# A change to a kernel

A Trainium2 kernel in raw Bass. Each change is traced through the code before it is run; then its result is given, and at the end why.

## The inputs

From the reference program:

~~~python
kernel_name = 'mk_conv_attn_hybrid_d4_conv_nchw256_r4_72a9dc'
~~~

The reference program's inputs, by name, type and shape:

~~~text
x: float32 [4, 64, 16, 16]
L0_conv_Wq: float32 [8, 64]
L0_conv_bq: float32 [8]
L0_conv_Wk: float32 [8, 64]
L0_conv_bk: float32 [8]
L0_conv_Wv: float32 [64, 64]
L0_conv_bv: float32 [64]
L0_conv_gamma: float32 [1]
L1_conv_gn_w: float32 [64]
L1_conv_gn_b: float32 [64]
L1_conv_w_in: float32 [64, 64]
L1_conv_w_dw: float32 [32, 1, 3, 3]
L1_conv_row_wd: float32 [32, 32]
L1_conv_row_bd: float32 [32]
L1_conv_row_wv: float32 [32, 32]
L1_conv_row_bv: float32 [32]
L1_conv_col_wd: float32 [32, 32]
L1_conv_col_bd: float32 [32]
L1_conv_col_wv: float32 [32, 32]
L1_conv_col_bv: float32 [32]
L1_conv_w_out: float32 [64, 32]
L2_attn_W: float32 [64, 64]
L2_ffn_W_gat: float32 [64, 16]
L2_ffn_att_src: float32 [4, 4]
L2_ffn_att_dst: float32 [4, 4]
L2_ffn_b_gat: float32 [16]
L2_ffn_ln_gamma: float32 [16]
L2_ffn_ln_beta: float32 [16]
L2_ffn_W1: float32 [4, 64, 128]
L2_ffn_b1: float32 [4, 128]
L2_ffn_W2: float32 [4, 128, 64]
L2_ffn_b2: float32 [4, 64]
L2_ffn_edge_index: int32 [2, 262144]
L3_attn_w_qkv: float32 [192, 64]
L3_attn_w_proj: float32 [64, 64]
L3_attn_b_proj: float32 [64]
L3_attn_rel_bias: float32 [31]
L3_ffn_gate_w: float32 [64, 16]
L3_ffn_gate_b: float32 [16]
L3_ffn_w1: float32 [16, 64, 128]
L3_ffn_w2: float32 [16, 64, 128]
L3_ffn_w3: float32 [16, 128, 64]
~~~

## The kernel

This version passes the check below. Parts that the changes do not touch are left out, as marked.

~~~python
from contextlib import ExitStack
import concourse.bass as bass
from concourse import mybir
ALU = mybir.AluOpType
ACT = mybir.ActivationFunctionType
AX = mybir.AxisListType
F32 = mybir.dt.float32
F16 = mybir.dt.float16
F32R = mybir.dt.float32r
BF16 = mybir.dt.bfloat16
I32 = mybir.dt.int32
RMAX = bass.bass_isa.ReduceOp.max
P = 128
B, C, HW = 4, 64, 16
NB = HW * HW
M = B * NB
T = M // P
HALF = M // 2
C8 = C // 8
INNER = 32
SIDE = HW // 2
PIX = SIDE * SIDE
HEADS, NEXP, HID = 4, 4, 128
GD = HEADS * NEXP
EDGES = 262144
EC = EDGES // P
NODE_BITS = 10
LAST = M - 1
KEY0 = M * M
HCH = 256
NCH = EC // HCH
STEPS = 16
BINS = 32
ROUNDS = 2
SLOTS = 8 * ROUNDS
EARLY = 4
MORE = -(-EC // SLOTS) - 1
BIG = 1e30
WS, AH, AD = 16, 8, 8
QKV = 4 * P + C
FE = 16
EPS = 1e-5
PARTS_A = [("ident", P, P), ("wqk", C + 1, 32 + C8), ("wv", C + 1, C), ("gamma", C, 1),
# ... lines 44 to 46 left out
PARTS_B = [("w_attn", C, C), ("triu", C, C), ("w_gat", C, GD), ("att_col", GD, 2), ("head_rows", GD, HEADS * P),
           ("att_row", P, 2 * GD), ("b_gat", P, GD), ("ln_gamma", P, GD), ("ln_beta", P, GD),
           ("order", P, FE), ("w1", C, NEXP * HID), ("b1", HID, NEXP), ("w2", HID, NEXP * C), ("b2", 1, NEXP * C), ("sel_uv", 40, 2 * HEADS)]
PARTS_C = [("wq_pad", P, 2 * P), ("wk_pad", P, 2 * P), ("wv3", P, C), ("w_proj", C + 1, C),
           ("window_bias", P, P), ("window_mask", P, P), ("gate", C + 1, FE), ("sel_gate", 3 * FE, FE), ("fold", P, C)]
PARTS_D = [("fw12", P, 2 * FE * HID), ("fw3", HID, FE * C)]
def width(parts):
    return sum(n for _, _, n in parts)
def columns(parts):
    at, out = 0, {}
    for name, rows, n in parts:
        out[name] = (rows, at, n)
        at += n
    return out
def build(nc, x, edges, wa, wb, wc, wd, out):
    with ExitStack() as ctx:
        def sb(name, shape, dt=F32):
            return ctx.enter_context(nc.sbuf_tensor(name, shape, dt))
        made = {}
        def S(name):
            if name not in made:
                made[name] = ctx.enter_context(nc.semaphore(name))
            return made[name]
        WA, WB = (sb(n, [P, width(p)]) for n, p in (("WA", PARTS_A), ("WB", PARTS_B)))
        shared = sb("shared", [P, 2 * EC])
        EI = shared[:, :].bitcast(I32).rearrange("p (r c) -> p r c", r=2)
        absent = shared[:, :].bitcast(BF16).rearrange("p (i m) -> p i m", i=T)
        WC = shared[:, 0:width(PARTS_C)]
        def places(*tensors):
            with ExitStack() as lot:
                return [lot.enter_context(nc.sbuf_tensor(name, [P, n], dt)) for name, n, dt in tensors]
        (FW12r,) = places(("FW12r", 2 * 2 * FE * HID, F32R))
        FW12 = FW12r[:, :].rearrange("p (k n) -> p k n", k=2)
        CT = sb("CT", [P, T, M])
        (FW3r,) = places(("FW3r", 2 * FE * C, F32R))
        FW3 = FW3r[:, :].rearrange("p (e k n) -> p e k n", e=FE, k=2)
        key = sb("key", [P, EC])
        place = {}
        for t, p in ((WA, PARTS_A), (WB, PARTS_B), (WC, PARTS_C)):
            for name, (rows, at, n) in columns(p).items():
                place[name] = t[0:rows, at:at + n]
        def W(name):
            return place[name]
        ident = W("ident")
        ps = ctx.enter_context(nc.psum_tensor("ps", [P, 8, 512], F32))
        X0 = sb("X0", [C + 1, M])
        x1 = sb("x1", [C, M])
        tok = sb("tok", [P, T, C])
        nrm = sb("nrm", [P, T, C])
        centred = sb("centred", [P, T, C])
        nrmT = sb("nrmT", [C + 1, M])
        vT = nrm
        _, FH, NR, NH, _, WQr, _, GT, _, UVr = places(("pad_f", 3584, F32), ("FHr", 4096, F32R), ("N4r", M, F32R), ("N4h", M, F32R),
                               ("pad_g", 1024, F32), ("WQr", 2 * QKV, F32R), ("pad_h", 4096 - 2 * QKV, F32), ("GTr", M, F32R),
                               ("pad_u", 6144, F32), ("UVr", M, F32R))
        big = sb("big", [P, 96 * 256], F32)
        at = CT[:, 3:5, :].rearrange("p a n -> p (a n)").rearrange("p (i m) -> p i m", i=T)
        atT = CT[:, 5:7, :].rearrange("p a n -> p (a n)").rearrange("p (b u n) -> p b u n", b=B, u=2)
        small = sb("small", [P, 1024])
        ones = sb("ones", [P, P])
        mean64 = sb("mean64", [C, C])
        halfneg = sb("halfneg", [P, T])
        iota_h = sb("iota_h", [P, M], F16)
        ident_h = sb("ident_h", [P, 384 + P + 384], BF16)
        iota_i = CT[:, 0, :].bitcast(I32)
        hi16, lo16 = shared[:, 0:M].bitcast(BF16), shared[:, M:2 * M].bitcast(BF16)
        gtmp = sb("gtmp", [P, 640])
        gates_hi = sb("gates_hi", [P, T * FE], F32R)
        selr = sb("selr", [3 * FE, FE], F32R)
        seluv = sb("seluv", [40, 2 * HEADS], F32R)
        uv_hi = sb("uv_hi", [P, 2 * HEADS * T], F32R)
        block = ctx.enter_context(nc.Block())
        def part(a, n, rows=P):
            return big[0:rows, a:a + n]
        def onehot_hist():
            n = BINS * HCH // 2
            hot = [part(SLOTS * 3 * M // 4 + k * n, n).bitcast(BF16).rearrange("p (g q) -> p g q", q=4 * BINS) for k in range(3)]
            return hot[0:2], hot[2]
        def onehot_slots():
            n = SLOTS * M // 2
            return (part(0, n).bitcast(BF16).rearrange("p (s m) -> p s m", s=SLOTS),
                    part(n, n // 2).bitcast(BF16).rearrange("p (s m) -> p s m", s=SLOTS))
        def hext():
            return L1[:, 0:T * P].rearrange("p (i h k) -> p i h k", i=T, h=HEADS)
        def hT():
            return x1[0:GD, :]
        def attw_all():
            return L1[0:GD, 1280:1280 + HEADS * P]
        def att_w(h):
            return L1[0:GD, 1280 + h * P:1280 + (h + 1) * P]
        def vrow(h):
            return part((2560, 7680)[h % 2], M)
        def zring(n):
            return part((14848, 15872, 16896, 23040)[n % 4], M)
        def ering(n):
            return part(17920 + (n % 4) * M, M)
        def wring(n):
            return part(3584 + (n % 4) * M, M)
        def gated_outputs():
            return [part(3584 + e * 512, 512).rearrange("p (i c) -> p i c", i=T) for e in range(NEXP)]
        def aggT():
            return part(9728, M)
        def hid(e):
            return part(10752 + (e % 2) * M, M) if e else shared[:, 2 * M:3 * M]
        def expert(e):
            return part(12800 + e * 512, 512)
        def q3():
            return part(0, 2 * M).rearrange("p (a n) -> p a n", a=2)
        def k3():
            return part(2 * M, 2 * M).rearrange("p (a n) -> p a n", a=2)
        def vx():
            return L1[:, :].rearrange("p (i h k) -> p i h k", i=T, h=AH)
        def weighted():
            return part(0, 2 * M).rearrange("p (a n) -> p a n", a=2)
        def wbias():
            return part(4672, P)
        def below_max(r):
            return part(4800 + (r % 2) * 2048, 2048).rearrange("p (g q n) -> p g q n", g=4, q=4)
        def negmax(r):
            return gt(16 * r, 16).rearrange("p (g q) -> p g q", g=4)
        def pT():
            return part(14848, 8192).rearrange("p (r g t a q) -> p r g t a q", r=T // 2, g=4, t=2, a=2)
        def nrm2():
            return part(8704, T * P).rearrange("p (i c) -> p i c", i=T)
        def fsil(n):
            return part((n % 3) * 512, 512)
        def fhid(n):
            return part(1536 + (n % 4) * 512, 512)
        def fhid_r(n, k):
            return FH[:, (2 * (n % 4) + k) * 512:(2 * (n % 4) + k + 1) * 512]
        def fungated(n):
            return part(16896 + (n % 3) * 512, 512)
        def gates48():
            return part(18432, T * 3 * FE).rearrange("p (i k) -> p i k", i=T)
        def facc():
            return part(18944, M)
        def tokens_r():
            return NR[:, :]
        def tokens_hi():
            return NH[:, :]
        def fw_raw():
            return part(9728, width(PARTS_D)), part(9728, 2 * FE * HID), part(9728 + 2 * FE * HID, FE * C)
        def fdiff():
            return part(23040, P)
        def fexp():
            return part(23168, P)
        def gt(a, n):
            return gtmp[:, a:a + n]
        def gat_d():
            return gt(312, 8)
        def gat_e():
            return gt(320, 8)
        def cut(a, n, rows=P):
            return small[0:rows, a:a + n]
        nmax, ssum, rsum = cut(0, 8), cut(8, 8), cut(16, 8)
        st6, mv = cut(24, 48), cut(72, 16)
        vareps, rstd = cut(88, 8), cut(96, 8)
        gmu, gdc, gA, gB = cut(104, 4, C), cut(108, 4, C), cut(112, 4, C), cut(116, 4, C)
        nbd = cut(120, 4)
        histblk, hist = cut(128, BINS), cut(160, BINS, BINS)
        keys = cut(192, SLOTS)
        dstf, srcf = cut(216, SLOTS), cut(240, SLOTS)
        rest, restall = cut(264, 1), cut(265, 1)
        bigcol = cut(266, 1)
        carrier = cut(267, 1)
        asd = cut(272, 64)
        mx = cut(336, 32)
        uv = cut(368, 64)
        as8, as2 = cut(432, 32), cut(464, 32)
        as2n = cut(496, 32)
        gate_cols = cut(528, 32)
        uvp = cut(688, T * 40).rearrange("p (i k) -> p i k", i=T)
        mv3 = cut(624, 16)
        st3 = cut(640, 48)
        keyi = sb("keyi", [P, SLOTS], I32)
        dsti, srci = sb("dsti", [P, SLOTS], I32), sb("srci", [P, SLOTS], I32)
        flag = sb("flag", [1, 1], I32)
        groups = sb("groups", [1, 1], I32)
        histrow = sb("histrow", [1, M])
        ehot = sb("ehot", [1, P])
        L1 = sb("L1", [P, 2048])
        qs, ks = L1[0:C8, 0:M], L1[0:C8, M:2 * M]
        pool_a = L1[0:C, 0:512]
        pooled = L1[0:C, 512:768]
        yp = L1[0:C, 768:1024]
        padded = L1[:, 1024:1124].rearrange("p (h w) -> p h w", h=10)
        conv = L1[:, 1124:1188].rearrange("p (h w) -> p h w", h=SIDE)
        cex = L1[:, 1188:1252]
        ysilu = L1[:, 1252:1316]
        gex = L1[:, 1316:1380]
        dE = L1[:, 1380:1508]
        vS = L1[:, 1508:1636]
        sa = L1[:, 0:256].rearrange("p (s r n) -> p s r n", s=2, r=2)
        sbv = L1[:, 256:512].rearrange("p (s r n) -> p s r n", s=2, r=2)
        so = L1[:, 512:768].rearrange("p (s r n) -> p s r n", s=2, r=2)
        ysum, ycol = L1[:, 1636:1700], L1[:, 1700:1764]
        ymix = L1[:, 1764:1828]
        Z = L1[0:PIX, 768:1024].rearrange("p (b c) -> p b c", b=B)
        Gm = L1[0:C, 0:256]
        Pm = L1[0:C, 256:512]
        Wm = L1[0:C, 512:576]
        def chain(eng, name):
            count = [0]
            def link(ins):
                count[0] += 1
                ins.then_inc(S(name), 1)
                eng.wait_ge(S(name), count[0])
                return ins
            return link
        def bank(b, n=512, rows=P):
            return ps[0:rows, b, 0:n]
        def bank2(b, rows=P):
            return ps[0:rows, b:b + 2, :].rearrange("p a n -> p (a n)")
        def expert_bank(e):
            return 6 + e % 2 if e else 4
        def weigh(eng, n):
            eng.wait_ge(S("e"), n + 1)
            if n >= 4:
                eng.wait_ge(S("w_used"), n - 3)
            if n % 2:
                return nc.gpsimd.tensor_tensor(wring(n), ering(n), CT[:, n % T, :], ALU.mult)
            return nc.vector.scalar_tensor_tensor(out=wring(n), in0=ering(n), scalar=1.0, in1=CT[:, n % T, :], op0=ALU.min,
                                                  op1=ALU.mult)
        CONSTANTS = ("x_ones", "nrmT_ones", "mean64", "halfneg", "ones", "iota", "bigcol", "ehot0", "ehot")
        def made_until(name):
            return CONSTANTS.index(name) + 1
# ... lines 273 to 305 left out
            def inv_sqrt(n, rows, cols):
                pool.wait_ge(S("vareps"), n)
                nc.gpsimd.tensor_tensor(rstd[0:rows, 0:cols], vareps[0:rows, 0:cols], halfneg[0:rows, 0:cols],
                                        ALU.pow).then_inc(S("rstd"), 1)
# ... lines 310 to 336 left out
            def rest_of(lo, full, hi):
                return nc.gpsimd.tensor_tensor(lo, full, hi.bitcast(F32), ALU.subtract)
# ... lines 339 to 349 left out
        MORE_STEPS = 2 * ROUNDS + 3
        @block.tensor
        def _(pe):
            mm = nc.tensor.matmul
            def source_scores(pe, mm, h):
                if h >= 2:
                    pe.wait_ge(S("mx"), (h - 1) * T)
                for u in range(2):
                    last = mm(bank(2 * (h % 2) + u), att_w(h), hT()[:, u * HALF:(u + 1) * HALF], start=True, stop=True)
                last.then_inc(S("as_psum"), 1)
            def expert_hidden(pe, mm, e):
                if e >= 2:
                    pe.wait_ge(S("hid"), e)
                for h in range(2):
                    last = mm(bank((4 if e else 0) + h), W("w1")[:, e * HID:(e + 1) * HID],
                              nrmT[0:C, h * HALF:(h + 1) * HALF], start=True, stop=True)
                last.then_inc(S("hid_psum"), 1)
            def expert_out(pe, mm, e):
                pe.wait_ge(S("hid"), e + 1)
                if e >= 3:
                    pe.wait_ge(S("expert_sb"), e - 1)
                mm(bank(expert_bank(e)), ones[0:1, :], W("b2")[:, e * C:(e + 1) * C].unsqueeze(1).to_broadcast([1, T, C]),
                   start=True, stop=False)
                for i in range(T):
                    last = mm(ps[:, expert_bank(e), i * C:(i + 1) * C], hid(e)[:, i * P:(i + 1) * P],
                              W("w2")[:, e * C:(e + 1) * C], start=False, stop=i == T - 1)
                last.then_inc(S("expert_psum"), 1)
            def f_out(pe, mm, n):
                e, h = n // 2, n % 2
                for l, lot in enumerate(("fhid_hi", "fhid_lo")):
                    pe.wait_ge(S(lot), n + 1)
                    last = mm(bank(6 + h), FW3r[:, e * P:(e + 1) * P], fhid_r(n, l), start=e == 0 and l == 0,
                              stop=e == FE - 1 and l == 1)
                last.then_inc(S("f_psum"), 1)
# ... lines 384 to 399 left out
            def histogram(pe, mm, c):
                pe.wait_ge(S("hist_onehot"), c + 1)
                pe.wait_ge(S("hist_steps"), c + 1)
                for g in range(HCH // 4):
                    last = mm(ps[:, 5, 0:P], ohh[:, g], ohl[c % 2][:, g], start=c == 0 and g == 0,
                              stop=c == NCH - 1 and g == HCH // 4 - 1, skip_group_check=True)
                last.then_inc(S("hist_mm"), 1)
# ... lines 407 to 475 left out
            def transpose_norm(n):
                pe.wait_ge(S("nrm"), n)
                for i in range(T):
                    last = nc.tensor.transpose(ps[0:C, i // 4, (i % 4) * P:(i % 4 + 1) * P], nrm[:, i, :], ident)
                last.then_inc(S("nrmT_psum"), 1)
# ... lines 481 to 538 left out
                            for s in range(SLOTS):
                                last = mm(bank(6 + n % 2), src_hot[:, s, j * P:(j + 1) * P], dst_hot[:, s, :],
                                          start=s == 0, stop=s == SLOTS - 1)
                            last.then_inc(S("more_psum"), 1)
                pe.wait_ge(S("more_sb"), further * (2 * T) + 1)
            def counts_turned(pe, h, dt, b):
                for g in range(4):
                    last = nc.tensor.transpose(ps[:, b, g * P:(g + 1) * P], CT[:, 4 * h + g, dt * P:(dt + 1) * P], ident)
                last.then_inc(S("countsT"), 1)
            pe.wait_ge(S("count_sb"), 2 * T)
            for dt in range(T):
                if dt >= 2:
                    pe.wait_ge(S("absent_dve" if dt % 2 else "absent_act"), dt // 2)
                counts_turned(pe, 0, dt, 6 + dt % 2)
            pe.wait_ge(S("histrow"), 16)
            pe.wait_ge(S("constants"), made_until("ehot"))
            pe.wait_ge(S("expert_sb"), 1)
            for h in range(2):
                last = mm(bank(4 + h), ehot[:, :], histrow[:, h * HALF:(h + 1) * HALF], start=True, stop=True)
            last.then_inc(S("last_row_psum"), 1)
            pe.wait_ge(S("last_row"), 1)
            for dt in range(T):
                if dt >= 4:
                    pe.wait_ge(S("absent_act"), dt + 1)
                elif dt == 3:
                    pe.wait_ge(S("absent_dve"), T // 2)
                elif dt == 2:
                    pe.wait_ge(S("absent_act"), T // 2)
                counts_turned(pe, 1, dt, 4 + dt % 4)
            pe.wait_ge(S("absent_act"), T // 2 + T)
            expert_hidden(pe, mm, 1)
            for e in range(2, NEXP):
                expert_hidden(pe, mm, e)
                source_scores(pe, mm, e)
                expert_out(pe, mm, e - 1)
            expert_out(pe, mm, NEXP - 1)
            pe.wait_ge(S("uv"), 1)
            pe.wait_ge(S("expert_sb"), NEXP)
            for i in range(T):
                last = nc.tensor.transpose(ps[0:40, 4 + i // 4, (i % 4) * P:(i % 4 + 1) * P], uvp[:, i, :], ident)
            last.then_inc(S("uvT_psum"), 1)
            pe.wait_ge(S("uv_r"), 2)
            def rows_of(h):
                if h >= 2:
                    pe.wait_ge(S("z"), (h - 1) * T)
                if h >= 1:
                    pe.wait_ge(S("v_row"), h)
                for k, b0 in ((HEADS + h, 4), (h, 2 * (h % 2))):
                    for u in range(2):
                        last = mm(bank(b0 + u), seluv[:, k:k + 1].to_broadcast([40, P]), UVr[0:40, u * HALF:(u + 1) * HALF],
                                  start=True, stop=True)
                last.then_inc(S("uv_rows"), 1)
            pe.wait_ge(S("hext"), 1)
            rows_of(0)
            for h in range(HEADS):
                if h + 1 < HEADS:
                    rows_of(h + 1)
                for j in range(T):
                    pe.wait_ge(S("w_odd" if j % 2 else "w_even"), (h * T + j) // 2 + 1)
                    for u in range(2):
                        last = mm(ps[32 * h:32 * h + 32, 6 + u, :], hext()[:, j, h, :],
                                  wring(h * T + j)[:, u * HALF:(u + 1) * HALF], start=j == 0, stop=j == T - 1)
                    last.then_inc(S("w_used"), 1)
            pe.wait_ge(S("agg_sb"), 1)
            for i in range(T):
                last = nc.tensor.transpose(ps[:, i // 4, (i % 4) * P:(i % 4 + 1) * P], aggT()[:, i * P:(i + 1) * P], ident)
            last.then_inc(S("agg_psum"), 1)
            def transpose_twice(n):
                pe.wait_ge(S("nrm2"), n)
                for i in range(T):
                    last = nc.tensor.transpose(ps[:, i // 4, (i % 4) * P:(i % 4 + 1) * P], nrm2()[:, i, :], ident)
                last.then_inc(S("twice_psum"), 1)
            transpose_twice(1)
            pe.wait_ge(S("tokens_r"), 2)
            pe.wait_ge(S("wqkv_lo"), 1)
            for k, s in enumerate(("q3_psum", "k3_psum")):
                for a in range(2):
                    for h in range(2):
                        for l in range(2):
                            c = l * QKV + (2 * k + a) * P
                            last = mm(bank(4 * (1 - k) + 2 * a + h), WQr[:, c:c + P], tokens_r()[:, h * HALF:(h + 1) * HALF],
                                      start=l == 0, stop=l == 1)
                last.then_inc(S(s), 1)
            pe.wait_ge(S("q3_sb"), 1)
            pe.wait_ge(S("k3_sb"), 1)
            pe.wait_ge(S("k3_half"), 1)
            qT, kT = q3(), k3()
            def window_scores(pe, mm, r):
                if r >= 1:
                    pe.wait_ge(S("biased"), r)
                for q in range(4):
                    i, a = 2 * r + q // 2, q % 2
                    for g in range(4):
                        last = mm(ps[:, g, q * P:(q + 1) * P], qT[32 * g:32 * g + 32, a, i * P:(i + 1) * P],
                                  kT[32 * g:32 * g + 32, a, i * P:(i + 1) * P], start=True, stop=True)
                last.then_inc(S("s_psum"), 1)
            def window_turn(pe, r):
                pe.wait_ge(S("below_max"), r + 1)
                if r >= 1:
                    pe.wait_ge(S("pT"), r)
                for g in range(4):
                    for q in range(4):
                        last = nc.tensor.transpose(ps[:, 4 + g, q * P:(q + 1) * P], below_max(r)[:, g, q, :], ident)
                last.then_inc(S("sT_psum"), 1)
            window_scores(pe, mm, 0)
            for i in range(T):
                for l in range(2):
                    c = l * QKV + 4 * P
                    last = mm(ps[:, 4, i * C:(i + 1) * C], tokens_r()[:, i * P:(i + 1) * P], WQr[:, c:c + C],
                              start=l == 0, stop=l == 1)
            last.then_inc(S("v3_psum"), 1)
            pe.wait_ge(S("v3_sb"), 1)
            for r in range(T // 2):
                if r + 1 < T // 2:
                    window_scores(pe, mm, r + 1)
                window_turn(pe, r)
            pe.wait_ge(S("pT"), T // 2)
            for a in range(2):
                for i in range(T):
                    for g in range(4):
                        last = mm(ps[32 * g:32 * g + 32, 2 * a + i // 4, (i % 4) * P:(i % 4 + 1) * P], vx()[:, i, 4 * a + g, :],
                                  pT()[:, i // 2, g, i % 2, a, :], start=True, stop=True)
                last.then_inc(S("weighted_psum"), 1)
            for a in range(2):
                pe.wait_ge(S("weighted"), a + 1)
                for i in range(T):
                    last = nc.tensor.transpose(ps[:, 4 + 2 * a + i // 4, (i % 4) * P:(i % 4 + 1) * P],
                                               weighted()[:, a, i * P:(i + 1) * P], ident)
                last.then_inc(S("o3_psum"), 1)
            pe.wait_ge(S("o3_sb"), 1)
            for i in range(T):
                last = nc.tensor.transpose(ps[0:C, 2 + i // 4, (i % 4) * P:(i % 4 + 1) * P], nrm[:, i, :], ident)
            last.then_inc(S("o3T_psum"), 1)
            pe.wait_ge(S("o3T_sb"), 1)
            for i in range(T):
                last = mm(ps[:, 4, i * C:(i + 1) * C], nrmT[:, i * P:(i + 1) * P], W("w_proj"), start=True, stop=True)
            last.then_inc(S("l3_out"), 1)
            transpose_twice(2)
            pe.wait_ge(S("nrmT4_sb"), 1)
            for i in range(T):
                last = mm(ps[:, 4, i * FE:(i + 1) * FE], nrmT[:, i * P:(i + 1) * P], W("gate"), start=True, stop=True)
            last.then_inc(S("logit_psum"), 1)
            for i in range(T):
                last = nc.tensor.transpose(ps[0:C, 6 + i // 4, (i % 4) * P:(i % 4 + 1) * P], tok[:, i, :], ident)
            last.then_inc(S("tokT_psum"), 1)
            def f_hidden(pe, mm, n):
                e, h = n // 2, n % 2
                if h == 0 and e % 4 == 0:
                    pe.wait_ge(S("fw_lo"), e // 4 + 1)
                if n >= 2:
                    pe.wait_ge(S("fhid_u"), n - 1)
                for k in range(2):
                    for l in range(2):
                        c = (2 * e + k) * HID
                        last = mm(bank(3 * (n % 2) + k), FW12[:, l, c:c + HID], tokens_r()[:, h * HALF:(h + 1) * HALF],
                                  start=l == 0, stop=l == 1)
                    last.then_inc(S("fhid_psum"), 1)
            pe.wait_ge(S("tokens_r"), 4)
            f_hidden(pe, mm, 0)
            pe.wait_ge(S("ldiff"), 1)
            f_hidden(pe, mm, 1)
            pe.wait_ge(S("gates48"), 1)
            for i in range(T):
                last = nc.tensor.transpose(ps[0:3 * FE, 2 + 3 * (i // 4), (i % 4) * P:(i % 4 + 1) * P], gates48()[:, i, :], ident)
            last.then_inc(S("gatesT_psum"), 1)
            pe.wait_ge(S("selr"), 1)
            pe.wait_ge(S("gatesT"), 2)
            pe.wait_ge(S("tokT"), 1)
            for n in range(2 * FE):
                if n >= 2:
                    f_hidden(pe, mm, n)
                if n == 4:
                    pe.wait_ge(S("fw_lo"), 5)
                if n >= 4:
                    f_out(pe, mm, n - 4)
                if n >= 2:
                    pe.wait_ge(S("fgated"), n - 1)
                mm(bank(3 * (n % 2) + 2), selr[:, n // 2:n // 2 + 1].to_broadcast([3 * FE, P]),
                   GT[0:3 * FE, (n % 2) * HALF:(n % 2 + 1) * HALF], start=True, stop=True).then_inc(S("gate_rows"), 1)
            for n in range(2 * FE - 4, 2 * FE):
                f_out(pe, mm, n)
            for h in range(2):
                pe.wait_ge(S("facc_1" if h else "facc_0"), 1)
                mm(bank(h, rows=C), W("fold"), facc()[:, h * HALF:(h + 1) * HALF], start=True,
                   stop=True).then_inc(S("fold_psum"), 1)
        @block.scalar
        def _(act):
            fn = nc.scalar.activation
            def lo_steps(act, c):
                if c >= 2:
                    act.wait_ge(S("hist_mm"), c - 1)
                else:
                    act.wait_ge(S("digits"), 1)
                lo_hot = onehot_hist()[0][c % 2]
                for k in range(STEPS):
                    v = BINS - STEPS + k
                    last = fn(lo_hot[:, :, 4 * v:4 * v + 4], lo16[:, c * HCH:(c + 1) * HCH].rearrange("p (g q) -> p g q", q=4),
                              ACT.Sign, bias=W("steps")[:, k:k + 1])
                last.then_inc(S("hist_steps"), 1)
            def count_out(act, n):
                act.wait_ge(S("count_psum"), n + 1)
                h, j = n // T, n % T
                nc.scalar.copy(CT[:, j, h * HALF:(h + 1) * HALF], bank(6 + n % 2)).then_inc(S("count_sb"), 1)
            act.wait_ge(S("qk_psum"), 1)
            nc.scalar.copy(qs[:, :], bank2(0, C8)).then_inc(S("q_sb"), 1)
            act.wait_ge(S("v_psum"), 1)
            nc.scalar.copy(vT[:, :, :].rearrange("p i c -> p (i c)"), bank(4)).then_inc(S("v_sb"), 1)
            for i in range(T):
                act.wait_ge(S("emax"), i // 2 + 1)
                fn(at[:, i, :], ps[:, i // 2, (i % 2) * NB:(i % 2 + 1) * NB], ACT.Exp, bias=nmax[:, i:i + 1],
                   accum_out=ssum[:, i:i + 1]).then_inc(S("eexp"), 1)
            for b in (1, 3):
                act.wait_ge(S("attnT"), b + 1)
                act.wait_ge(S("attnT_sb"), b)
                nc.scalar.copy(atT[:, b].rearrange("p u n -> p (u n)"), bank(b)).then_inc(S("attnT_sb"), 1)
            count_out(act, 0)
            count_out(act, 1)
            act.wait_ge(S("wa_in"), 16)
            lo_steps(act, 0)
# ... lines 758 to 799 left out
            def no_edge(act, h, dt, b):
                act.wait_ge(S("countsT"), h * T + dt + 1)
                fn(absent[:, dt, h * HALF:(h + 1) * HALF], bank(b), ACT.Relu, scale=-BIG, bias=bigcol).then_inc(S("absent_act"), 1)
# ... lines 803 to 819 left out
            def v_row(act, h):
                act.wait_ge(S("uv_rows"), h + 1)
                nc.scalar.copy(vrow(h), bank2(4)).then_inc(S("v_row"), 1)
# ... lines 823 to 854 left out
            for r in range(T // 2):
                act.wait_ge(S("sT_psum"), r + 1)
                fn(pT()[:, r].rearrange("p g t a q -> p (g t a q)"), ps[:, 4:8, :].rearrange("p g n -> p (g n)"),
                   ACT.Exp).then_inc(S("pT"), 1)
# ... lines 859 to 876 left out
            def hidden_hi(n):
                act.wait_ge(S("fgated"), n + 1)
                if n >= 4:
                    act.wait_ge(S("f_psum"), n - 3)
                nc.scalar.copy(fhid_r(n, 0), fhid(n)).then_inc(S("fhid_hi"), 1)
            def silu(n):
                act.wait_ge(S("fhid_psum"), 2 * n + 1)
                if n >= 3:
                    act.wait_ge(S("fhid_u"), n - 2)
                fn(fsil(n), bank(3 * (n % 2)), ACT.Silu).then_inc(S("fsil"), 1)
# ... lines 887 to 898 left out
        def _(dve):
            V = nc.vector
            link = chain(dve, "dve_chain")
            bins = [0]
            DVE_BINS = 2 * BINS - STEPS
            def hist_bins(c, digit, v0, v1, col):
                lo_hot, hi_hot = onehot_hist()
                for v in range(v0, v1):
                    V_last = V.tensor_scalar((lo_hot[c % 2] if digit == 0 else hi_hot)[:, :, 4 * v:4 * v + 4],
                                             (lo16, hi16)[digit][:, bass.ds(col, HCH)].rearrange("p (g q) -> p g q", q=4),
                                             float(v), None, ALU.is_equal)
                return V_last
            def early_bins(n):
                for _ in range(n):
                    c, k = bins[0] // DVE_BINS, bins[0] % DVE_BINS
                    if k == BINS - STEPS and c >= 1:
                        dve.wait_ge(S("hist_mm"), c)
                    digit, v = (0, k) if k < BINS - STEPS else (1, k - (BINS - STEPS))
                    last = hist_bins(c, digit, v, v + 1, c * HCH)
                    if k == DVE_BINS - 1:
                        last.then_inc(S("hist_onehot"), 1)
                    bins[0] += 1
# ... lines 921 to 1117 left out
            def list_edges(link):
                for r in range(ROUNDS):
                    link(V.max(keys[:, 8 * r:8 * r + 8], key[:, :]))
                    link(V.match_replace(key[:, :], keys[:, 8 * r:8 * r + 8], key[:, :], -1.0))
            def slots_onehot(link):
                link(V.tensor_scalar(keyi[:, :], keys, -1.0, float(KEY0), ALU.mult, ALU.add))
                V.tensor_scalar(dsti[:, :], keyi[:, :], NODE_BITS, None, ALU.logical_shift_right)
                link(V.tensor_scalar(srci[:, :], keyi[:, :], M - 1, None, ALU.bitwise_and))
                V.tensor_copy(dstf, dsti[:, :])
                link(V.tensor_copy(srcf, srci[:, :]))
                for s in range(SLOTS):
                    last = V.tensor_scalar(onehot_slots()[0][:, s, :], iota_h[:, :], srcf[:, s:s + 1], None, ALU.is_equal)
                return last
            def dst_onehot(h):
                for s in range(SLOTS):
                    last = V.tensor_scalar(onehot_slots()[1][:, s, :], iota_h[:, h * HALF:(h + 1) * HALF], dstf[:, s:s + 1],
                                           None, ALU.is_equal)
                return last
            def are_keys_left():
                dve.wait_ge(S("left_max"), 1)
                V.tensor_scalar(flag[:, :], restall[0:1, :], 0.5, None, ALU.is_gt).then_inc(S("flag"), 1)
                dve.wait_ge(S("flag"), 1)
            def general_path():
                more = dve.value_load(flag[0:1, 0:1], min_val=0, max_val=1)
                with dve.If(more > 0):
# ... lines 1143 to 1154 left out
                    with dve.Fori(0, further) as r:
                        steps = [0]
                        def link_more(ins):
                            steps[0] += 1
                            ins.then_inc(S("more_chain"), 1)
                            dve.wait_ge(S("more_chain"), r * MORE_STEPS + steps[0])
                            V.tensor_copy(carrier, bigcol)
# ... lines 1162 to 1164 left out
                        for h in range(2):
                            dst_onehot(h).then_inc(S("more_onehot"), 1)
                            for j in range(T):
                                n = h * T + j
                                dve.wait_ge(S("more_psum"), r * (2 * T) + (n + 1))
                                piece = CT[:, j, h * HALF:(h + 1) * HALF]
                                V.tensor_tensor(piece, bank(6 + n % 2), piece, ALU.add).then_inc(S("more_sb"), 1)
                    dve.wait_ge(S("more_sb"), further * (2 * T) + 1)
                    V.tensor_copy(carrier, bigcol)
            def absent_edges():
                for dt in range(1, T, 2):
                    dve.wait_ge(S("countsT"), dt + 1)
                    V.tensor_scalar(absent[:, dt, 0:HALF], bank(7), 0.0, BIG, ALU.is_equal, ALU.mult).then_inc(S("absent_dve"), 1)
                dve.wait_ge(S("last_row_psum"), 1)
                V.tensor_tensor(CT[:, T - 1, :], bank2(4), CT[:, T - 1, :], ALU.add).then_inc(S("last_row"), 1)
            def graph_projections():
                dve.wait_ge(S("count_psum"), T)
# ... lines 1182 to 1204 left out
            def source_destination():
                a4 = asd.rearrange("p (i s h) -> p i s h", i=T, s=2)
                return a4[:, :, 0, :], a4[:, :, 1, :]
# ... lines 1208 to 1223 left out
                link(V.tensor_tensor(m3, m3, ad_, ALU.add))
                link(V.scalar_tensor_tensor(out=m3, in0=m3, scalar=0.2, in1=m3, op0=ALU.mult, op1=ALU.max))
                V.tensor_tensor(u3[:, :, 0, :], ad_, m3, ALU.subtract)
                link(V.scalar_tensor_tensor(out=u3[:, :, 1, :], in0=ad_, scalar=0.2, in1=m3, op0=ALU.mult,
                                            op1=ALU.subtract))
                link(V.tensor_copy(uv_hi[:, :], uv))
                by8, hi8 = (z.rearrange("p (i k) -> p i k", i=T) for z in (uv, uv_hi[:, :].bitcast(F32)))
                V.tensor_copy(uvp[:, :, 0:8], hi8)
                V.tensor_tensor(uvp[:, :, 32:40], by8, hi8, ALU.subtract).then_inc(S("uv"), 1)
                def zed(n):
                    h, j = n // T, n % T
                    dve.wait_ge(S("v_row"), h + 1)
                    if n >= 4:
                        dve.wait_ge(S("e"), n - 3)
                    V.scalar_tensor_tensor(out=zring(n), in0=bank2(2 * (h % 2)), scalar=as8[:, j * HEADS + h:j * HEADS + h + 1],
                                           in1=vrow(h), op0=ALU.add, op1=ALU.max).then_inc(S("z"), 1)
                for n in range(4):
                    zed(n)
                for n in range(0, HEADS * T, 2):
                    weigh(dve, n).then_inc(S("w_even"), 1)
                    for k in (n + 4, n + 5):
                        if k < HEADS * T:
                            zed(k)
                dve.wait_ge(S("agg_psum"), 1)
                ag = ps[:, 0:2, :].rearrange("p a (i k) -> p (a i) k", k=32)
                den, agg, sc = gt(0, 32), gt(32, P), gt(160, 32)
                link(V.tensor_scalar(den, ag[:, :, NEXP], 1e-16, None, ALU.add))
                link(V.reciprocal(den, den))
                g4 = agg.rearrange("p (i h k) -> p i h k", i=T, h=HEADS)
                link(V.tensor_tensor(agg.rearrange("p (i k) -> p i k", k=NEXP), ag[:, :, 0:NEXP],
                                     den.unsqueeze(2).to_broadcast([P, T * HEADS, NEXP]), ALU.mult))
                g3 = agg.rearrange("p (i g) -> p i g", i=T)
                link(V.tensor_tensor(g3, g3, W("b_gat").unsqueeze(1).to_broadcast([P, T, GD]), ALU.add))
                for i in range(T):
                    last = V.bn_stats(st3[:, i * 6:i * 6 + 6], g3[:, i, :])
                link(last)
                for i in range(T):
                    last = V.bn_aggr(mv3[:, 2 * i:2 * i + 2], st3[:, i * 6:i * 6 + 6])
                link(last)
                V.tensor_scalar(vareps, mv3[:, 1:2 * T:2], EPS, None, ALU.add).then_inc(S("vareps"), 1)
                link(V.tensor_tensor(g3, g3, mv3[:, 0:2 * T:2].unsqueeze(2).to_broadcast([P, T, GD]), ALU.subtract))
                dve.wait_ge(S("rstd"), 4)
                link(V.tensor_tensor(g3, g3, rstd.unsqueeze(2).to_broadcast([P, T, GD]), ALU.mult))
                link(V.tensor_tensor(g3, g3, W("ln_gamma").unsqueeze(1).to_broadcast([P, T, GD]), ALU.mult))
                link(V.tensor_tensor(g3, g3, W("ln_beta").unsqueeze(1).to_broadcast([P, T, GD]), ALU.add))
                link(V.tensor_reduce(sc.rearrange("p (i k) -> p i k", i=T), g4.rearrange("p i h k -> p i k h"), AX.X, ALU.add))
                link(V.tensor_scalar(sc, sc, 0.25, None, ALU.mult))
                m1, m2, oh1, oh2 = gt(192, 8), gt(200, 8), gt(208, 32), gt(240, 32)
                top2(sc, NEXP, m1, m2, oh1, oh2, gt(272, 32), gt(304, 8))
                V.tensor_tensor(gat_d(), m2, m1, ALU.subtract).then_inc(S("topd2"), 1)
                dve.wait_ge(S("gexp"), 1)
                g1, g2 = gt(328, 8), gt(336, 8)
                link(V.tensor_scalar(g1, gat_e(), 1.0, None, ALU.add))
                link(V.reciprocal(g1, g1))
                link(V.tensor_tensor(g2, gat_e(), g1, ALU.mult))
                gates = gt(344, 32)
                mix(gates, NEXP, g1, g2, oh1, oh2)
                ga = gates.rearrange("p (i k) -> p i k", i=T)
                dve.wait_ge(S("expert_sb"), NEXP)
                prod = gated_outputs()
                V.tensor_copy(gate_cols, gates).then_inc(S("gate_cols"), 1)
                for e in range(2):
                    last = V.tensor_tensor(prod[e], expert(e).rearrange("p (i c) -> p i c", i=T),
                                           ga[:, :, e:e + 1].to_broadcast([P, T, C]), ALU.mult)
                link(last)
                for e in range(NEXP):
                    if e >= 2:
                        dve.wait_ge(S("gated_outputs"), e - 1)
                    V.tensor_tensor(tok[:, :, :], tok[:, :, :], prod[e], ALU.add).then_inc(S("t3_part"), 1)
                    dve.wait_ge(S("t3_part"), e + 1)
            def top2(vals, n, m1, m2, oh1, oh2, tmp, w):
                def by(z):
                    return z.rearrange("p (i k) -> p i k", i=T)
                def each(z):
                    return z.unsqueeze(2).to_broadcast([P, T, n])
                order = W("order")[:, 0:n].unsqueeze(1).to_broadcast([P, T, n])
                for m, oh in ((m1, oh1), (m2, oh2)):
                    link(V.tensor_reduce(m, by(vals), AX.X, ALU.max))
                    link(V.tensor_tensor(by(oh), by(vals), each(m), ALU.is_equal))
                    link(V.tensor_tensor(by(oh), by(oh), order, ALU.mult))
                    link(V.tensor_reduce(w, by(oh), AX.X, ALU.max))
                    link(V.tensor_tensor(by(oh), by(oh), each(w), ALU.is_equal))
                    if m is m1:
                        link(V.scalar_tensor_tensor(out=tmp, in0=oh, scalar=-BIG, in1=vals, op0=ALU.mult, op1=ALU.add))
                        vals = tmp
            def mix(gates, n, g1, g2, oh1, oh2):
                def by(z):
                    return z.rearrange("p (i k) -> p i k", i=T)
                V.tensor_tensor(by(gates), by(oh1), g1.unsqueeze(2).to_broadcast([P, T, n]), ALU.mult)
                link(V.tensor_tensor(by(oh2), by(oh2), g2.unsqueeze(2).to_broadcast([P, T, n]), ALU.mult))
                link(V.tensor_tensor(gates, gates, oh2, ALU.add))
            def tokens_lo(n):
                dve.wait_ge(S("tokens_hi"), n)
                dve.wait_ge(S("tokens_r"), 2 * n - 1)
                V.tensor_tensor(tokens_r()[C:P, :], ps[C:P, 0:2, :].rearrange("p a n -> p (a n)"), tokens_hi()[C:P, :].bitcast(F32),
                                ALU.subtract).then_inc(S("tokens_r"), 1)
            def window_attention():
                layer_norm(5, dup=True)
                dve.wait_ge(S("wc_in"), 16)
                link(V.tensor_tensor(wbias(), W("window_bias"), W("window_mask"), ALU.add))
                tokens_lo(1)
                dve.wait_ge(S("k3_psum"), 1)
                V.tensor_copy(k3()[:, 0, :], bank2(0)).then_inc(S("k3_sb"), 1)
                for r in range(T // 2):
                    dve.wait_ge(S("s_psum"), r + 1)
                    if r >= 2:
                        dve.wait_ge(S("sT_psum"), r - 1)
                    scores = below_max(r).rearrange("p g q n -> p (g q) n")
                    V.tensor_tensor(scores, ps[:, 0:4, :].rearrange("p g (q n) -> p (g q) n", q=4),
                                    wbias().unsqueeze(1).to_broadcast([P, 16, P]), ALU.add).then_inc(S("biased"), 1)
                    dve.wait_ge(S("biased"), r + 1)
                    link(V.tensor_reduce(negmax(r), below_max(r), AX.X, ALU.max, negate=True))
                    V.tensor_tensor(scores, scores, gt(16 * r, 16).unsqueeze(2).to_broadcast([P, 16, P]),
                                    ALU.add).then_inc(S("below_max"), 1)
                rd = gt(0, 64).rearrange("p (a i g) -> p a i g", a=2, i=T)
                for a in range(2):
                    o9 = ps[:, 4 + 2 * a:6 + 2 * a, :].rearrange("p b (i g k) -> p (b i) g k", i=4, g=4)
                    dve.wait_ge(S("o3_psum"), a + 1)
                    link(V.reciprocal(rd[:, a], o9[:, :, :, AD]))
                    heads = nrm[:, :, 4 * a * AD:4 * (a + 1) * AD].rearrange("p i (g k) -> p i g k", g=4)
                    last = V.tensor_tensor(heads, o9[:, :, :, 0:AD], rd[:, a].unsqueeze(3).to_broadcast([P, T, 4, AD]), ALU.mult)
                last.then_inc(S("o3_sb"), 1)
                dve.wait_ge(S("l3_out"), 1)
                tv = tok[:, :, :].rearrange("p i c -> p (i c)")
                link(V.tensor_tensor(tv, bank(4), tv, ALU.add))
            def last_ffn():
                layer_norm(6, dup=True)
                lg, m1, m2, oh1, oh2 = gt(64, 128), gt(192, 8), gt(200, 8), gt(208, 128), gt(336, 128)
                def by(z):
                    return z.rearrange("p (i k) -> p i k", i=T)
                dve.wait_ge(S("logit_psum"), 1)
                link(V.tensor_reduce(m1, by(ps[:, 4, 0:T * FE]), AX.X, ALU.max))
                V.tensor_tensor(by(fdiff()), by(ps[:, 4, 0:T * FE]), m1.unsqueeze(2).to_broadcast([P, T, FE]),
                                ALU.subtract).then_inc(S("ldiff"), 1)
                tokens_lo(2)
                dve.wait_ge(S("fexp"), 1)
                top2(fexp(), FE, m1, m2, oh1, oh2, lg, gt(464, 8))
                link(V.memset(gates48(), 0.0))
                g0, g1, g2 = gt(472, 8), gt(480, 8), gt(488, 8)
                link(V.tensor_tensor(g0, m1, m2, ALU.add))
                link(V.reciprocal(g0, g0))
                V.tensor_tensor(g1, m1, g0, ALU.mult)
                link(V.tensor_tensor(g2, m2, g0, ALU.mult))
                gates = gt(496, 128)
                mix(gates, FE, g1, g2, oh1, oh2)
                link(V.tensor_copy(gates_hi[:, :], gates))
                V.tensor_copy(gates48()[:, :, 0:FE], by(gates_hi[:, :].bitcast(F32)))
                V.tensor_tensor(gates48()[:, :, 2 * FE:3 * FE], by(gates), by(gates_hi[:, :].bitcast(F32)),
                                ALU.subtract).then_inc(S("gates48"), 1)
                def gated(n):
                    dve.wait_ge(S("fhid_u"), n + 1)
                    dve.wait_ge(S("gate_rows"), n + 1)
                    if n >= 4:
                        dve.wait_ge(S("fhid_lo"), n - 3)
                        dve.wait_ge(S("fhid_hi"), n - 3)
                    V.tensor_tensor(fhid(n), bank(3 * (n % 2) + 2), fungated(n), ALU.mult).then_inc(S("fgated"), 1)
                def ungated(n):
                    dve.wait_ge(S("fsil"), n + 1)
                    dve.wait_ge(S("fhid_psum"), 2 * n + 2)
                    V.tensor_tensor(fungated(n), bank(3 * (n % 2) + 1), fsil(n), ALU.mult).then_inc(S("fhid_u"), 1)
                ungated(0)
                ungated(1)
                dve.wait_ge(S("gatesT_psum"), 1)
                V.tensor_copy(GT[0:3 * FE, HALF:M], bank(5, rows=3 * FE)).then_inc(S("gatesT"), 1)
                gated(0)
                for n in range(2, 2 * FE):
                    ungated(n)
                    gated(n - 1)
                gated(2 * FE - 1)
                dve.wait_ge(S("f_psum"), 2 * FE - 1)
                V.tensor_copy(facc()[:, 0:HALF], bank(6)).then_inc(S("facc_0"), 1)
                for h in range(2):
                    half = x1[:, h * HALF:(h + 1) * HALF]
                    dve.wait_ge(S("fold_psum"), h + 1)
                    V.tensor_tensor(half, bank(h, rows=C), half, ALU.add).then_inc(S("out_ready"), 1)
            l0()
            l1()
            l2_attention()
            graph_projections()
            histogram()
            are_keys_left()
            general_path()
            absent_edges()
            graph_attention()
            window_attention()
            last_ffn()
def packed(parts, pieces):
    import numpy as np
    out = np.zeros((P, width(parts)), np.float32)
    for name, (rows, at, n) in columns(parts).items():
        out[0:rows, at:at + n] = pieces[name].reshape(rows, n)
    return out
def layouts(v):
    import numpy as np
    f = np.float32
    def rows(w, b):
        return np.concatenate([w.T, b[None, :]], 0)
    def down(a, n):
        return np.concatenate([a] * n, 0)
    def diagonal(w):
        out = np.zeros((B, INNER, B, INNER), f)
        for b in range(B):
            out[b, :, b, :] = w.T
        return out.reshape(P, P)
    stretch = np.zeros((SIDE, HW), f)
    for o in range(HW):
        near, far = o // 2, o // 2 + (1 if o % 2 else -1)
        if 0 <= far < SIDE:
            stretch[near, o], stretch[far, o] = 0.75, 0.25
        else:
            stretch[near, o] = 1.0
    upsample = np.einsum("ho,wp->hwop", stretch, stretch).reshape(PIX, NB)
    def by_group(w):
        out = np.zeros((C, 2, 4, 32), f)
        out[:, :, :, 0:AD] = w.T.reshape(C, 2, 4, AD)
        return out.reshape(C, 2 * P)
# ... lines 1440 to 1449 left out
    a = {
# ... lines 1451 to 1457 left out
        "same_quad": np.tile(np.eye(4, dtype=f), (BINS, BINS)), "sum_quad": np.repeat(np.eye(BINS, dtype=f), 4, 0),
# ... lines 1459 to 1482 left out
def kernel(**inputs):
# ... lines 1484 to 1490 left out
    aps = {n: nc.dram_tensor(n, a.shape, mybir.dt.from_np(a.dtype), kind="ExternalInput").ap() for n, a in arrays.items()}
    out = nc.dram_tensor("out", (B, C, NB), F32, kind="ExternalOutput").ap()
# ... lines 1493 to 1496 left out
~~~

## The check

Each version is built for the chip and then run in the instruction-level simulator with its race detector on. The run must end, and the outputs must be finite and agree with the reference within bounds. A version can fail by a data race, a semaphore race, a deadlock, NaN or inf, wrong values, a read of memory that it has not written, or a refusal by the build. The simulator fills memory that was never written with NaN and refuses most reads of bytes that still belong to an earlier tile.

## Change 1, to the kernel above

~~~diff
--- before.py
+++ after.py
@@ -641,6 +641,7 @@
                         last = nc.tensor.transpose(ps[:, 4 + g, q * P:(q + 1) * P], below_max(r)[:, g, q, :], ident)
                 last.then_inc(S("sT_psum"), 1)
             window_scores(pe, mm, 0)
+            window_scores(pe, mm, 1)
             for i in range(T):
                 for l in range(2):
                     c = l * QKV + 4 * P
@@ -649,7 +650,7 @@
             last.then_inc(S("v3_psum"), 1)
             pe.wait_ge(S("v3_sb"), 1)
             for r in range(T // 2):
-                if r + 1 < T // 2:
+                if 2 <= r + 1 < T // 2:
                     window_scores(pe, mm, r + 1)
                 window_turn(pe, r)
             pe.wait_ge(S("pT"), T // 2)
~~~

### Trace

1. The diff, in order.
- Hunk 1 adds `window_scores(pe, mm, 1)` directly after `window_scores(pe, mm, 0)`, ahead of the v3 matmuls. It touches PSUM banks 0 to 3, reads of `q3()` and `k3()`, a wait on `biased` and an increment of `s_psum`.
- Hunk 2 changes the guard in the r loop from `r + 1 < T // 2` to `2 <= r + 1 < T // 2`, so the call with argument 1 at r=0 drops out.

2. Sizes. B=4, NB=256, M=1024, T=8, so T // 2 = 4. Before the change the PE order is: scores 0, v3, wait `v3_sb`, scores 1, turn 0, scores 2, turn 1, scores 3, turn 2, turn 3. After it: scores 0, scores 1, v3, wait `v3_sb`, turn 0, scores 2, turn 1, scores 3, turn 2, turn 3. Each argument 0 to 3 is still issued once, and `s_psum` still reaches 4 in the same order.

3. The added call at r=1. `pe.wait_ge(S("biased"), r)` waits for biased >= 1. Vector code for r=0: `dve.wait_ge(S("s_psum"), r + 1)`, then the add that reads `ps[:, 0:4, :]` and increments `biased`. That add needs s_psum >= 1, which comes from the last matmul of scores 0, already issued. Does anything earlier on Vector need v3? Before this loop `window_attention` waits, among others, on `wc_in`, in `tokens_lo(1)` and on `k3_psum`, all of which were satisfied before PE had passed its waits on `q3_sb`, `k3_sb` and `k3_half`. `below_max(0)` writes need `wbias`, which is on the chain. So `biased` reaches 1 without v3.

4. Could the scalar engine order matter? The v3 evacuation incrementing `v3_sb` lies in left-out lines (823 to 854), on ScalarE or elsewhere. It waits for `v3_psum`, now issued after biased >= 1. A cycle would need `biased` 1 to depend on `v3_sb`. The printed Vector waits on that path contain no `v3_sb`, and the Vector queue does not wait on `pT` in this loop. The printed exponentials come after the left-out block: `act.wait_ge(S("sT_psum"), r + 1)`, which follow turn 0 on PE in either order. This closes without a cycle.

5. Vector for r=1: it needs s_psum >= 2, now available earlier. `if r >= 2: dve.wait_ge(S("sT_psum"), r - 1)` places no wait at r=1, so Vector may write `below_max(1)` = part(6848, 2048) earlier than before. Who else uses big[6848:8896]? `below_max(0)` is part(4800, 2048), ending at 6848; the two are disjoint. `nrm2()` is part(8704, 1024), columns 8704 to 9728, overlapping 8704 to 8896. Its last readers before this write are the transposes in `transpose_twice(1)`, issued before q3. `tokens_lo(1)` waits for `tokens_hi` 1, a product of `twice_psum`, whose last transpose is the final reader; matmuls complete in program order. So those reads finished before r=0.

6. Other aliases of the earlier write: q3 is part(0, 2048), k3 is part(2048, 2048), ending at 4096. The v3 products use `vx()` in L1 and bank 4. WQr sits in a separately placed region whose offset into `big` must be compared. In `places` the offsets in words are pad_f 3584, FHr to 7680, N4r 7680 to 8704, N4h 8704 to 9728, pad_g to 10752, WQr from 10752 to 10752 + 2·576 = 11904. `places` releases its allocations and `big` is then allocated at the same start, so NR occupies big columns 7680 to 8704.

7. `tokens_r()` is NR, read by the v3 matmuls: `tokens_r()[:, i * P:(i + 1) * P]` as stationary operand. `below_max(1)` spans 6848 to 8896 and covers NR completely. Before the change, scores 1 came after `pe.wait_ge(S("v3_sb"), 1)`, so s_psum 2 implied that the v3 reads were over, and Vector's r=1 write was ordered after them. Is that still so? Now s_psum reaches 2 on the last matmul of scores 1, before the first v3 matmul. Vector then passes `dve.wait_ge(S("s_psum"), 2)` and writes `scores` over big 6848 to 8896, with no other wait at r=1.

8. Hand run: PE waits for biased 1, runs 16 score matmuls, increments s_psum to 2, then runs 16 v3 matmuls reading NR. Vector after biased 1 does the reduction and the second add of r=0, then the r=1 add. Whether it lands during or after v3 in time, no semaphore goes from v3 to that write: `v3_psum` is awaited by no printed Vector line, and `below_max` increments run the other way. `below_max(0)` stays clear of NR.

9. Remaining places: banks 0 to 3 are rewritten by scores 1 only after biased 1, and v3 is in bank 4, whose earlier q3 contents were released by `q3_sb`. Turn 0 writes banks 4 to 7 after `v3_sb`. These close.

10. Weighing: no deadlock is found and the counts agree. The unordered pair is v3's read of NR against Vector's write of `below_max(1)`; a race detector should report it before any output comparison. Wrong values would be its later symptom. The forecast is a data race in SBUF.

Verdict before the run: it fails with a data race (chance of passing: 5 in 100).

### Result

The version failed with a data race.

~~~text
RaceCondition: Single-core race (core 0)
WRITE(big) without proper synchronization with prior op READ(N4r) which is PE instruction #1168, but this WRITE is only synchronized with PE instructions through #1166.
Prior Instruction I-1942 :  PE Matmult out=[dt.float32@ps_set+2048:[[4096, 128], [1, 64]]] in=[dt.float32r@WQr_set+1088:[[1152, 128], [1, 64]], dt.float32r@N4r_set:[[1024, 128], [1, 128]]] start_tensor_calc=False stop_tensor_calc=True tile_size=(128, 128) tile_position=(0, 0) 
Current Instruction I-4385 : DVE TensorTensor wait:S[s_psum]>=2 out=[dt.float32@big_set+6848:[[24576, 128], [1, 2048]]] in=[dt.float32@ps_set:[[4096, 128], [1, 2048]], dt.float32@big_set+4672:[[24576, 128], [0, 16], [1, 128]]] op=AluOpType.add  update:S[biased]++1
~~~

## Trying a fix

Steps 7 and 8 found this: the DVE WRITE(big) at column 6848 is `below_max(1)`, the READ(N4r) is PE's last v3 matmul, #1168, and `s_psum`>=2 covers PE only through #1166. Vector's r=1 write needs its own wait on `v3_psum`.

~~~diff
--- before.py
+++ after.py
@@ -1330,4 +1330,6 @@
                     if r >= 2:
                         dve.wait_ge(S("sT_psum"), r - 1)
+                    if r == 1:
+                        dve.wait_ge(S("v3_psum"), 1)
                     scores = below_max(r).rearrange("p g q n -> p (g q) n")
                     V.tensor_tensor(scores, ps[:, 0:4, :].rearrange("p g (q n) -> p (g q) n", q=4),
~~~

The last v3 matmul increments `v3_psum`, and PE matmuls complete in order, so all reads of N4r precede the write. PE needs only `biased` 1 to reach v3, which Vector gives at r=0, so no cycle forms. A new wait adds no increment. The remaining risk is that left-out scalar code relied on `s_psum` 2 coming after `v3_sb`; that looks unlikely, since its likely target is L1. Chance of passing: 93 in 100.

The patched version passed the check.

The run confirms that the wait on `v3_psum` orders the r=1 write; the patched version was not run on a chip. It cures the fault and keeps scores 1 ahead of v3, but gives up any overlap of Vector's r=1 add with v3. The cause's "PE's last v3 matmul, #1168" is false: `WQr_set+1088` (576 + 512) and `ps_set+2048` make it i=0, l=1, the second of 16. The forecast's L1 target for `v3_sb` was a guess at left-out lines.

## Why change 1 failed

The deciding rule is this: a write must be ordered after the last read of the same bytes, and a semaphore covers only PE work issued before its increment. Before the change, `window_scores(pe, mm, 1)` was issued behind the v3 matmuls on PE, so its increment of `s_psum` covered these reads.

A chip is exposed too: the Trainium skill's architecture overview treats unsynchronised access by independent engines as a real hazard. Vector first has a reduction and an add of r=0 to do, so the timing may hide it; not run.

The trace in hindsight. The forecast was right, by the real cause. Step 7 decided it, on the offsets that step 6 supplied, and they recount: 3584, 7680, 8704, 9728, 10752, 11904. Step 8's 16 score matmuls and 16 v3 matmuls also hold.

Step 4 rested on left-out lines for who raises `v3_sb`, and step 5 on left-out lines for how `tokens_hi` follows `twice_psum`. The failing run settles the missing order between v3 and the r=1 add. It does not by itself settle step 4's deadlock doubt, but the patched version keeps the same PE order, adds a Vector wait and ran to the end.

To carry over. When work that raises a semaphore is moved ahead of other work on the same queue, list what each waiter on that semaphore then reads and writes with no other wait to order it. Compare those offsets, aliases from released allocations included, with what the overtaken work reads and writes: a pair of which at least one is a write needs its own order.
